# A change to a kernel

A Trainium2 kernel in raw Bass. Each change is traced through the code before it is run; then its result is given, and at the end why.

## The inputs

From the reference program:

~~~python
kernel_name = 'mk_decoder_preln_d2_seqx_r4_f2d535'
~~~

The reference program's inputs, by name, type and shape:

~~~text
x: float32 [8, 256, 256]
ctx_1024: float32 [8, 256, 256]
mask_SxS2_ik0: int32 [256, 256]
L0_attn_W_Q: float32 [256, 1024]
L0_attn_b_Q: float32 [1024]
L0_attn_W_K: float32 [256, 256]
L0_attn_b_K: float32 [256]
L0_attn_W_V: float32 [256, 256]
L0_attn_b_V: float32 [256]
L0_attn_sink_scalars: float32 [64]
L0_attn_v_nulls: float32 [4, 256]
L0_attn_W_O: float32 [4, 256, 256]
L0_attn_W_O_bias: float32 [4, 256]
L0_xattn_Wq: float32 [256, 256]
L0_xattn_bq: float32 [256]
L0_xattn_Wk: float32 [256, 256]
L0_xattn_bk: float32 [256]
L0_xattn_Wv: float32 [256, 256]
L0_xattn_bv: float32 [256]
L0_xattn_scale: float32 [1, 1, 256]
L0_ffn_Wq: float32 [16, 64, 256]
L0_ffn_Wk: float32 [16, 64, 256]
L0_ffn_Wv: float32 [8, 64, 256]
L0_ffn_Ws: float32 [16, 8, 256]
L0_ffn_Wd: float32 [16, 8, 256]
L0_ffn_Wo: float32 [8, 256, 64]
L1_attn_context: float32 [2, 512, 192]
L1_attn_Wq: float32 [256, 1024]
L1_attn_Wk: float32 [192, 1024]
L1_attn_Wv: float32 [192, 1024]
L1_attn_Wout: float32 [1024, 256]
L1_attn_bout: float32 [256]
L1_xattn_w_q: float32 [256, 1024]
L1_xattn_w_k: float32 [256, 1024]
L1_xattn_w_v: float32 [256, 1024]
L1_xattn_out_w: float32 [256, 1024]
L1_xattn_out_b: float32 [256]
L1_ffn_w_in: float32 [1024, 256]
L1_ffn_w_out: float32 [256, 512]
L1_ffn_w1: float32 [1024, 256]
L1_ffn_w2: float32 [8, 256, 512]
L1_ffn_wg: float32 [2, 256]
L1_ffn_we: float32 [8, 256]
L1_ffn_gb: float32 [2]
L1_ffn_eb: float32 [8]
~~~

## The kernel

This version passes the check below. Parts that the changes do not touch are left out, as marked.

~~~python
from contextlib import ExitStack
import math
import numpy as np
import concourse.bass as bass
# ... lines 5 to 10 stand in the diff
P = 128
B, T, D = 8, 256, 256
TILES = B * T // P
TT = T // P
CC = D // P
LN_EPS = 1e-5
class Scope:
    semaphores = None
    def __init__(self, nc, stack, prefix):
        self.nc, self.stack, self.prefix = nc, stack, prefix
    def sb(self, name, shape, dtype=F32):
        return self.stack.enter_context(self.nc.sbuf_tensor(f"{self.prefix}_{name}", shape, dtype))
    def sem(self, name):
        return (Scope.semaphores or self.stack).enter_context(self.nc.semaphore(f"{self.prefix}_{name}"))
    def sems(self, name, n):
        return [self.sem(f"{name}{i}") for i in range(n)]
class Steps:
    def __init__(self, eng, sem, base=0, per=None):
        self.eng, self.sem, self.base, self.per, self.n = eng, sem, base, per, 0
    def did(self, instruction):
        instruction.then_inc(self.sem, 1)
        self.n += 1
    def wait(self):
        self.eng.wait_ge(self.sem, self.base + self.n)
    def link(self, instruction):
        self.did(instruction)
        self.wait()
    def end(self):
        assert self.per is None or self.n == self.per, (self.n, self.per)
def alone(eng, sem, value, passed):
    eng.wait_ge(sem, value)
    eng.sem_inc(passed, 1)
def chunked(w):
    return w.rearrange("(k p) n -> p k n", p=P)
def over_partitions(v, n):
    return v.rearrange("(a n) -> a n", a=1).to_broadcast([P, n])
HERE, AHEAD, OLD = "new", "ahead", "old"
def wait(eng, sem, value):
    if not isinstance(value, int) or value > 0:
        eng.wait_ge(sem, value)
def wait_alone(eng, sem, value, passed):
    if not isinstance(value, int) or value > 0:
        alone(eng, sem, value, passed)
def over_batches(eng, body):
    body(-1, False, True, False)
    body(0, True, True, False)
    with eng.Fori(0, B - 2) as i:
        body(i + 1, True, True, True)
    body(B - 1, True, False, True)
    body(B, False, False, True)
def units(b, lag, new, old, count=16):
# ... lines 62 to 67 stand in the diff
        self.own, self.variance_ready, self.std_ready = s.sem("own"), s.sem("variance_ready"), s.sem("std_ready")
        self.normalised, self.transposed, self.copied = (s.sems(n, TT) for n in ("normalised", "transposed", "copied"))
def normalise(nc, norm, x_all, xnT_all, ident, psum, loads, loaded):
    with ExitStack() as stack:
        run = norm.runs
        norm.runs += 1
        b0 = run * B
        s = Scope(nc, stack, f"ln{run}")
        stats = s.sb("stats", [P, TILES, 6])
        mean_var = s.sb("mean_var", [P, TILES, 2])
        std = s.sb("std", [P, TILES])
        rstd = s.sb("rstd", [P, TILES])
        shift = s.sb("shift", [P, TILES])
        eps = s.sb("eps", [P, 1])
        xn = s.sb("xn", [P, TT, D])
        psT = psum[:, 0:TT, :].rearrange("p t (c n) -> p t c n", n=P)
        variance_ready, std_ready = norm.variance_ready, norm.std_ready
        normalised, transposed, copied = norm.normalised, norm.transposed, norm.copied
        block = stack.enter_context(nc.Block())
        @block.sync
        def _(sp):
            for dst, src in loads:
                sp.dma_start(dst, src).then_inc(loaded, 16)
        @block.vector
        def _(dve):
            step = Steps(dve, norm.own, run * (TILES + 3))
            step.did(dve.memset(eps[:], LN_EPS))
            for t in range(TILES):
                step.did(dve.bn_stats(stats[:, t, :], x_all[:, t, :]))
            step.wait()
            for t in range(TILES):
                ins = dve.bn_aggr(mean_var[:, t, :], stats[:, t, :])
            ins.then_inc(variance_ready, 1)
            dve.wait_ge(std_ready, run + 1)
            step.link(dve.reciprocal(rstd[:], std[:]))
            step.link(dve.scalar_tensor_tensor(shift[:], mean_var[:, :, 0], -1.0, rstd[:], ALU.mult, ALU.mult))
            with dve.Fori(0, B) as b:
                for t in range(TT):
                    dve.wait_ge(transposed[t], b0 + b)
                    tile = b * TT + t
                    dve.tensor_scalar(xn[:, t, :], x_all[:, bass.ds(tile, 1), :], rstd[:, bass.ds(tile, 1)],
                                      shift[:, bass.ds(tile, 1)], ALU.mult, ALU.add).then_inc(normalised[t], 1)
        @block.tensor
        def _(pe):
            with pe.Fori(0, B) as b:
                for t in range(TT):
                    pe.wait_ge(normalised[t], b0 + b + 1)
                    pe.wait_ge(copied[t], b0 + b)
# ... lines 116 to 119 left out
        def _(act):
            act.wait_ge(variance_ready, run + 1)
            act.activation(std[:], mean_var[:, :, 1], ACT.Sqrt, bias=eps[:, 0:1]).then_inc(std_ready, 1)
            with act.Fori(0, B) as b:
                for t in range(TT):
                    act.wait_ge(transposed[t], b0 + b + 1)
                    act.activation(xnT_all[:, bass.ds(b, 1), :, t * P:(t + 1) * P], psT[:, t, 0:CC, :],
                                   ACT.Copy).then_inc(copied[t], 1)
BR, NH, DH = 4, 16, 16
# ... lines 129 to 147 left out
def attention0(nc, norm, x_all, xnT_all, ident, psum, a):
    with ExitStack() as stack:
# ... lines 150 to 164 left out
        xnT = s.sb("xnT", [P, CC, T])
# ... lines 166 to 181 left out
        loaded, v_x_here = s.sem("loaded"), s.sem("v_x_here")
        projected, v_done, norm_done, turn_done, out_done = (
            s.sem(n) for n in ("projected", "v_done", "norm_done", "turn_done", "out_done"))
# ... lines 185 to 196 left out
        loads = [(wk[:], chunked(a["wk"])), (wks[:], chunked(a["wks"])), (wv[:], chunked(a["wv"])),
                 (wq[:], chunked(a["wq"])), (wqs[:], chunked(a["wqs"])), (wo[:], chunked(a["wo"])),
                 (bq[:], a["bq"]), (bk[:], a["bk"]), (bv[:], over_partitions(a["bv"], D)),
                 (rope[:], a["rope"]), (same_head[:], a["same_head"]), (head_mask[:], a["head_mask"]),
                 (sinks[:], over_partitions(a["sinks"], BR * NH)),
                 (vnull[:].rearrange("p r h d -> p (r h d)"), over_partitions(a["vnull"], BR * D)),
                 (bo[:].rearrange("p r d -> p (r d)"), over_partitions(a["bo"], BR * D))]
        normalise(nc, norm, x_all, xnT_all, ident, psum, loads, loaded)
        block = stack.enter_context(nc.Block())
        @block.sync
        def _(sp):
            with sp.Fori(0, B) as b:
                sp.wait_ge(v_done, b)
                sp.dma_start(xnT[:], xnT_all[:, bass.ds(b, 1), :, :]).then_inc(v_x_here, 16)
        @block.tensor
        def _(pe):
            pe.wait_ge(loaded, 16 * len(loads))
            def sum_half(b, unit, half):
# ... lines 215 to 221 left out
                lo = K1 + half * 256
                pe.matmul(psO[0:DH + 1, :].rearrange("p (r t) -> p r t", r=2)[:, :, P:T], v1[:, 1, u, :],
                          w[:, u % RING, lo:lo + 256].rearrange("p (r t) -> p r t", r=2), start=False, stop=True)\
                  .then_inc(summed, 1)
            def body(b, new, ahead, old):
# ... lines 227 to 231 left out
                def pass_through_spare(kind, i, when):
# ... lines 233 to 236 left out
                    if kind in "qk":
                        g = 0 if when == AHEAD else 1
                        lo = i * P if kind == "k" else (2 * i + g) * P
                        for v, weights in enumerate((wk, wks) if kind == "k" else (wq, wqs)):
                            for c in range(CC):
                                ins = pe.matmul(spare[:, v * T:(v + 1) * T], weights[:, c, lo:lo + P],
                                                xnT_all[:, bass.ds(bb, 1), c, :], start=(c == 0), stop=(c == CC - 1))
                        ins.then_inc(projected, 1)
                        spare_free = [(rot_made, rotations(b, kind, i, when) + 1)]
                    elif kind == "v":
                        pe.wait_ge(v_x_here, bb * 16 + 16)
                        for t in range(TT):
                            for c in range(CC):
                                ins = pe.matmul(spare[:, t * D:(t + 1) * D], xnT[:, c, t * P:(t + 1) * P], wv[:, c, :],
# ... lines 251 to 259 left out
                    elif kind == "regroup":
                        pe.wait_ge(sums_taken, (bb * NU + i // 2 * 4 + 4) * 2)
                        for k in range(4):
                            lo = i % 2 * 512 + k * P
                            ins = pe.transpose(spare[:, k * P:(k + 1) * P], sumT[:, i // 2 % 2, lo:lo + P], ident[:])
                        ins.then_inc(regrouped, 1)
                        spare_free = [(regroup_taken, bb * REGROUPS + i + 1)]
                    elif kind == "turn":
                        if i == 0:
                            pe.wait_ge(ctx_ready, bb * 4 + 4)
                        for k in range(4):
                            lo = 8 * (4 * (i % 2) + k)
                            ins = pe.transpose(spare[:, k * P:(k + 1) * P],
                                               ctxn[:, i // 2, lo:lo + 8, :].rearrange("p h d -> p (h d)"), ident[:])
# ... lines 274 to 281 left out
                for j, summed_unit in enumerate(units(b, SUM_LAG, new, old)):
# ... lines 283 to 304 left out
        def _(act):
            act.preload_act_table_set("natural_log_exp_and_others")
            act.wait_ge(consts, 1)
            def body(b, new, ahead, old):
                exists = {HERE: new, AHEAD: ahead, OLD: old}
                def take_turned(kind, i, when):
                    if kind == "turn":
                        act.wait_ge(turn_done, (b - 1) * 4 + i + 1)
                        wait(act, out_done, b - 1)
                        act.activation(ctxT[:, i // 2, 4 * (i % 2):4 * (i % 2) + 4, :],
                                       spare.rearrange("p (k n) -> p k n", k=4), ACT.Copy).then_inc(turn_taken, 1)
# ... lines 316 to 342 left out
        def _(pool):
# ... lines 344 to 350 left out
            def body(b, new, ahead, old):
                softplus_units = list(units(b, SOFTPLUS_LAG, new, old))
                for j in range(NU):
                    if softplus_units[j]:
                        u, n = softplus_units[j]
                        alone(pool, softplus_done, n + 1, passed)
                        for part in (w[:, u % RING, 0:K1].rearrange("p (r t) -> p r t", r=BR)[:, :, 0:P],
                                     w[:, u % RING, K1:UNIT].rearrange("p (r t) -> p r t", r=BR)):
                            ins = pool.affine_select(out=part, in_=part, compare_op=ALU.is_ge, fill=0.0, base=0,
# ... lines 360 to 391 left out
                    for kind, i, when in SPARE[j]:
                        if kind == "regroup" and i % 2 and (new if when == HERE else old):
# ... lines 394 to 396 left out
                            heads = slice(4 * q4, 4 * q4 + 4)
# ... lines 398 to 417 left out
        def _(dve):
            dve.wait_ge(loaded, 16 * len(loads))
# ... lines 420 to 431 left out
            def take_from_spare(b, kind, i, when):
                bb = b + 1 if when == AHEAD else b
                if kind in "qk":
# ... lines 435 to 437 left out
                    dve.wait_ge(projected, r + 1)
# ... lines 439 to 453 left out
                elif kind == "regroup":
                    bb = b if when == HERE else b - 1
                    q4 = i // 2
                    heads = slice(4 * q4, 4 * q4 + 4)
# ... lines 458 to 480 left out
            def body(b, new, ahead, old):
                exists = {HERE: new, AHEAD: ahead, OLD: old}
                below_sink, summed_units = list(units(b, THRESHOLD_LAG, new, old)), list(units(b, SUM_LAG, new, old))
                def take_sums(unit, half):
# ... lines 485 to 489 left out
                    lo = 32 * (u % 4)
                    dve.tensor_copy(sumT[lo:lo + DH + 1, u // 4 % 2, half * 512:(half + 1) * 512], psO[0:DH + 1, :])\
                       .then_inc(sums_taken, 1)
                def threshold(unit, branches):
                    u, n = unit
                    dve.wait_ge(silu_done, n + 1)
                    for r in branches:
                        for part in (w[:, u % RING, r * T:(r + 1) * T], w[:, u % RING, K1 + r * P:K1 + (r + 1) * P]):
                            ins = dve.scalar_tensor_tensor(part, part, sinks[:, r * NH + u:r * NH + u + 1], part,
# ... lines 499 to 526 left out
def linear_attention(nc, norm, x_all, xnT_all, ident, psum, a):
    with ExitStack() as stack:
# ... lines 529 to 535 left out
        xnT, ctxT = s.sb("xnT", [P, CC, T]), s.sb("ctxT", [P, CC, T])
# ... lines 537 to 544 left out
        loaded, x_here, ctx_here = s.sem("loaded"), s.sem("x_here"), s.sem("ctx_here")
        consts, own_dve, own_setup = s.sem("consts"), s.sem("own_dve"), s.sem("own_setup")
        projected, taken, features_raw = s.sem("projected"), s.sem("taken"), s.sem("features_raw")
# ... lines 548 to 552 left out
        loads = [(wq[:], chunked(a["wq"])), (wk[:], chunked(a["wk"])), (wv[:], chunked(a["wv"])),
                 (bq[:], over_partitions(a["bq"], D)), (bk[:], over_partitions(a["bk"], D)),
                 (bv[:], over_partitions(a["bv"], D)), (inv_scale[:], over_partitions(a["scale"], D)),
                 (same_head[:], a["same_head"]), (head_mask[:], a["head_mask"])]
        normalise(nc, norm, x_all, xnT_all, ident, psum, loads, loaded)
        block = stack.enter_context(nc.Block())
        @block.sync
        def _(sp):
            with sp.Fori(0, B) as b:
                sp.wait_ge(projected, b * 3)
                sp.dma_start(xnT[:], xnT_all[:, bass.ds(b, 1), :, :]).then_inc(x_here, 16)
                sp.dma_start(ctxT[:], a["ctxT"][bass.ds(b * D, D), :].rearrange("(k p) n -> p k n", p=P))\
                  .then_inc(ctx_here, 16)
        @block.tensor
        def _(pe):
            pe.wait_ge(loaded, 16 * len(loads))
            with pe.Fori(0, B) as b:
                pe.wait_ge(x_here, b * 16 + 16)
                pe.wait_ge(ctx_here, b * 16 + 16)
                pe.wait_ge(out_taken, b)
                for n, (src, weights) in enumerate(((ctxT, wk), (xnT, wq), (ctxT, wv))):
# ... lines 574 to 577 left out
                    ins.then_inc(projected, 1)
# ... lines 579 to 597 left out
        def _(act):
# ... lines 599 to 604 left out
            with act.Fori(0, B) as b:
# ... lines 606 to 617 left out
                act.activation(qT[:], psum[:, 4, :].rearrange("p (c t) -> p c t", c=CC), ACT.Copy).then_inc(qT_ready, 1)
        @block.vector
        def _(dve):
            dve.wait_ge(loaded, 16 * len(loads))
# ... lines 622 to 627 left out
            with dve.Fori(0, B) as b:
# ... lines 629 to 631 left out
                dve.wait_ge(projected, b * 3 + 1)
# ... lines 633 to 635 left out
                dve.wait_ge(projected, b * 3 + 2)
# ... lines 637 to 640 left out
                dve.wait_ge(projected, b * 3 + 3)
# ... lines 642 to 656 left out
                for c in range(CC):
                    lo = c * (P + 1)
                    dve.tensor_tensor(kv[:, c, 0:P], psum[:, 3, lo:lo + P], same_head[:], ALU.mult)
                    ins = dve.tensor_tensor(kv[:, c, P:KVW], psum[:, 3, lo + P:lo + P + 1].to_broadcast([P, HEADS_IN_CHUNK]),
# ... lines 661 to 707 left out
def switch_attention(nc, norm, x_all, xnT_all, ident, psum, a):
    with ExitStack() as stack:
# ... lines 710 to 717 left out
        loaded = s.sem("loaded")
        loads = [(wg[:], chunked(a["wg"])), (wv[:], chunked(a["wv"])), (rev[:], over_partitions(a["rev"], 8)),
                 (wq[:], chunked(a["wq"])), (wk[:], chunked(a["wk"])), (wo[:], chunked(a["wo"]))]
        normalise(nc, norm, x_all, xnT_all, ident, psum, loads, loaded)
        xnT = s.sb("xnT", [P, CC, T])
# ... lines 723 to 726 left out
        gates_x_here, projected, gates_taken, values_taken, sig_ready, own_gates, chosen = (
            s.sem(n) for n in ("gates_x_here", "projected", "gates_taken", "values_taken", "sig_ready", "own_gates",
# ... lines 729 to 751 left out
        def _(sp):
            with sp.Fori(0, B) as b:
                sp.wait_ge(projected, b * 3)
                sp.dma_start(xnT[:], xnT_all[:, bass.ds(b, 1), :, :]).then_inc(gates_x_here, 16)
            with sp.Fori(0, B) as b:
                sp.wait_ge(chosen, b + 1)
                sp.wait_ge(values_taken, b + 1)
                sp.wait_ge(v_ready, b * SH // MIX_HEADS)
                sp.dma_start(pv[:].rearrange("p t e d -> p t (e d)"), pv_all[:, bass.ds(b * TT, TT), :])\
                  .then_inc(mix_here, 16)
                sp.dma_start(mix[:].rearrange("p t h e -> p t (h e)"), mix_all[:, bass.ds(b * TT, TT), :])\
                  .then_inc(mix_here, 16)
        @block.gpsimd
        def _(pool):
# ... lines 766 to 794 left out
        def _(pe):
            pe.wait_ge(loaded, 16 * len(loads))
            with pe.Fori(0, B) as b:
                pe.wait_ge(gates_x_here, b * 16 + 16)
                pe.wait_ge(gates_taken, b)
                for t in range(TT):
                    for c in range(CC):
                        ins = pe.matmul(psum[:, 0, t * D:(t + 1) * D], xnT[:, c, t * P:(t + 1) * P], wg[:, c, :],
                                        start=(c == 0), stop=(c == CC - 1))
                ins.then_inc(projected, 1)
                pe.wait_ge(values_taken, b)
                for t in range(TT):
                    for c in range(CC):
                        ins = pe.matmul(psum[:, 1 + t, :], xnT[:, c, t * P:(t + 1) * P], wv[:, c, :],
                                        start=(c == 0), stop=(c == CC - 1))
                    ins.then_inc(projected, 1)
            pe.wait_ge(gates_taken, B)
            pe.wait_ge(values_taken, B)
            def beside_head(b, kind, i, when):
                bb = b + {HERE: 0, AHEAD: 1, OLD: -1}[when]
                if kind == "qk":
                    w = (wq, wk)[i % 2]
                    wait(pe, qk_taken, bb * QK_ITEMS + i)
                    for j in range(2):
                        lo = (i // 2 * 2 + j) * P
                        for c in range(CC):
                            ins = pe.matmul(beside[:, j * T:(j + 1) * T], w[:, c, lo:lo + P],
# ... lines 822 to 839 left out
            def body(b, new, ahead, old):
                exists = {HERE: new, AHEAD: ahead, OLD: old}
                turning, valuing = list(units(b, 1, new, old)), list(units(b, 2, new, old))
                for j in range(SH):
# ... lines 844 to 868 left out
                    if turning[j]:
# ... lines 870 to 872 left out
                        for half in range(TT):
                            for t in range(TT):
                                lo = half * T + t * P
                                ins = pe.transpose(psum[:, 4 + k % 2, lo:lo + P],
# ... lines 877 to 880 left out
        def _(act):
            with act.Fori(0, B) as b:
                act.wait_ge(projected, b * 3 + 1)
# ... lines 884 to 886 left out
                act.wait_ge(projected, b * 3 + 3)
                act.activation(pv_all[:, bass.ds(b * TT, TT), :], psum[:, 1:1 + TT, :], ACT.Copy)\
                   .then_inc(values_taken, 1)
            def body(b, new, ahead, old):
                exists = {HERE: new, AHEAD: ahead, OLD: old}
                turning = list(units(b, 1, new, old))
                for j in range(SH):
# ... lines 894 to 901 left out
                    for kind, i, when in SW_BESIDE.get(j, []):
# ... lines 903 to 905 left out
                        if kind == "qk":
                            act.wait_ge(qk_ready, bb * QK_ITEMS + i + 1)
                            m = i // 2
                            act.activation((qT, kT)[i % 2][:, 2 * m:2 * m + 2, :], beside.rearrange("p (j t) -> p j t", j=2),
                                           ACT.Copy, scale=(SDH ** -0.5 if i % 2 == 0 else 1.0)).then_inc(qk_taken, 1)
                        elif kind == "turn":
                            act.wait_ge(u_turned, bb * TT + i + 1)
                            act.activation(uT[:, i], ending.rearrange("p (k n) -> p k n", k=KO), ACT.Copy).then_inc(uT_ready, 1)
                    if turning[j]:
# ... lines 915 to 917 left out
                        act.activation(turned_w[:, k % 2], psum[:, 4 + k % 2, :].rearrange("p (j t) -> p j t", j=TT),
                                       ACT.Copy).then_inc(turned_taken, 1)
                    if old and j == 2:
                        act.wait_ge(added, b * (SH - 1))
                        wait(act, u_turned, (b - 1) * TT)
                        act.activation(u_b[:], u[:].rearrange("p t e d -> p t (e d)"), ACT.Copy).then_inc(u_copied, 1)
            over_batches(act, body)
        @block.vector
        def _(dve):
            dve.wait_ge(loaded, 16 * len(loads))
            with dve.Fori(0, B) as b:
# ... lines 929 to 931 left out
                dve.wait_ge(projected, b * 3 + 1)
# ... lines 933 to 983 left out
def turn_and_project(pe, psum, ident, o, oT, w, turned, turned_taken, out_ready, b, chunks):
    for t in range(TT):
        for g in range(chunks // 4):
            for i in range(4):
                lo = (4 * g + i) * P
                ins = pe.transpose(psum[:, 2 * t + g, i * P:(i + 1) * P], o[:, t, lo:lo + P], ident[:])
# ... lines 990 to 996 left out
def take_turned_output(act, psum, oT, turned, turned_taken, b):
    for n in range(4):
        act.wait_ge(turned, b * 4 + n + 1)
        act.activation(oT[:, n // 2, 4 * (n % 2):4 * (n % 2) + 4, :], psum[:, n, :].rearrange("p (k n) -> p k n", n=P),
                       ACT.Copy).then_inc(turned_taken, 1)
AH, AD = 8, 128
# ... lines 1003 to 1005 left out
def attention1(nc, norm, x_all, xnT_all, ident, psum, a):
    with ExitStack() as stack:
# ... lines 1008 to 1013 left out
        xnT, qT = s.sb("xnT", [P, CC, T]), s.sb("qT", [P, AH, T])
# ... lines 1015 to 1019 left out
        loaded, x_here = s.sem("loaded"), s.sem("x_here")
# ... lines 1021 to 1027 left out
        loads = []
        for dst, src in ((ctxT, a["ctxT"]), (wk, a["wk"]), (wv, a["wv"])):
            loads += [(dst[:, 0, :], src[0:P, :]), (dst[0:CTX - P, 1, :], src[P:CTX, :])]
        loads += [(wq[:], chunked(a["wq"])), (wo[:], chunked(a["wo"])), (bo[:], over_partitions(a["bo"], D))]
        normalise(nc, norm, x_all, xnT_all, ident, psum, loads, loaded)
        block = stack.enter_context(nc.Block())
        HALF = KEYS // 2
        parts = [("k", h, half) for h in range(AH) for half in range(2)] + \
                [("v", st, half) for st in range(KB) for half in range(2)]
        @block.sync
        def _(sp):
            with sp.Fori(0, B) as b:
                sp.wait_ge(q_ready, b * 4)
                sp.dma_start(xnT[:], xnT_all[:, bass.ds(b, 1), :, :]).then_inc(x_here, 16)
        @block.tensor
        def _(pe):
            pe.wait_ge(loaded, 16 * len(loads))
            for n, (kind, i, half) in enumerate(parts):
                if n >= 8:
                    pe.wait_ge((kv_act, kv_dve)[n % 2], (n - 8) // 2 + 1)
                for c, rows in enumerate((P, CTX - P)):
# ... lines 1049 to 1055 left out
            pe.wait_ge(kv_act, len(parts) // 2)
            pe.wait_ge(kv_dve, len(parts) // 2)
            with pe.Fori(0, B) as b:
                S0 = b * U
                pe.wait_ge(x_here, b * 16 + 16)
                pe.wait_ge(out_taken, b)
                for m in range(AH // 2):
                    if m >= 2:
                        pe.wait_ge(q_taken, b * 4 + m - 1)
                    for j in range(2):
                        for c in range(CC):
                            lo = (2 * m + j) * AD
                            ins = pe.matmul(psum[:, 6 + m % 2, j * T:(j + 1) * T], wq[:, c, lo:lo + AD], xnT[:, c, :],
                                            start=(c == 0), stop=(c == CC - 1))
                    ins.then_inc(q_ready, 1)
                for what, k in scores_softmax_value_order(U):
# ... lines 1072 to 1081 left out
                    elif what == "turn":
                        pe.wait_ge(exp_done, S0 + k + 1)
                        for half in range(2):
                            pe.wait_ge(half_taken[half], S0 + k)
                            for j in range(4):
                                lo = half * HALF + j * P
                                ins = pe.transpose(psum[:, 4 + half, j * P:(j + 1) * P], weights[k % 2][:, lo:lo + P],
# ... lines 1089 to 1101 left out
        def take_context(eng, n, copy, done):
            kind, i, half = parts[n]
# ... lines 1104 to 1107 left out
        def _(act):
            for n in range(0, len(parts), 2):
                take_context(act, n, lambda out, in_: act.activation(out, in_, ACT.Copy), kv_act)
            with act.Fori(0, B) as b:
                S0 = b * U
                for m in range(AH // 2):
                    act.wait_ge(q_ready, b * 4 + m + 1)
                    act.activation(qT[:, 2 * m:2 * m + 2, :], psum[:, 6 + m % 2, :].rearrange("p (j t) -> p j t", j=2),
                                   ACT.Copy, scale=SHARPEN * AD ** -0.5).then_inc(q_taken, 1)
# ... lines 1117 to 1122 left out
                def take_half(k):
# ... lines 1124 to 1126 left out
                    act.activation(turned_w[k % 2][:, HALF:KEYS], psum[:, 5, :], ACT.Copy).then_inc(half_taken[1], 1)
# ... lines 1128 to 1134 left out
        def _(dve):
            for n in range(1, len(parts), 2):
# ... lines 1137 to 1178 left out
def cross_attention1(nc, norm, x_all, xnT_all, ident, psum, a):
    with ExitStack() as stack:
# ... lines 1181 to 1183 left out
        HALF = HD // 2
# ... lines 1185 to 1193 left out
        loaded, ctx_here, own_setup, passed = (s.sem(n) for n in ("loaded", "ctx_here", "own_setup", "passed"))
# ... lines 1195 to 1200 left out
        loads = [(wv[:], chunked(a["wv"])), (wq[:], chunked(a["wq"])), (wk[:], chunked(a["wk"])),
                 (wo[:], chunked(a["wo"])), (bo[:], over_partitions(a["bo"], D)), (mask_i[:], chunked(a["mask"]))]
        normalise(nc, norm, x_all, xnT_all, ident, psum, loads, loaded)
# ... lines 1204 to 1207 left out
        def _(sp):
            with sp.Fori(0, B) as b:
                sp.wait_ge(v_ready, b * V)
                sp.dma_start(ctxT[:], a["ctxT"][bass.ds(b * D, D), :].rearrange("(k p) n -> p k n", p=P))\
                  .then_inc(ctx_here, 16)
        @block.tensor
        def _(pe):
            pe.wait_ge(loaded, 16 * len(loads))
            free = None
            def beside_head(b, kind, i, when):
# ... lines 1218 to 1222 left out
                if kind == "qk":
                    if i % 2:
                        pe.wait_ge(ctx_here, bb * 16 + 16)
                    for j in range(2):
                        lo = (i // 2 * 2 + j) * P
                        for c in range(CC):
                            src = ctxT[:, c, :] if i % 2 else xnT_all[:, bass.ds(bb, 1), c, :]
                            ins = pe.matmul(beside[:, j * T:(j + 1) * T], (wq, wk)[i % 2][:, c, lo:lo + P], src,
# ... lines 1231 to 1241 left out
                elif kind == "turn":
# ... lines 1243 to 1247 left out
                    for k in range(4):
                        lo = (4 * half + k) * P
                        ins = pe.transpose(ending[:, k * P:(k + 1) * P], o[:, t, lo:lo + P], ident[:])
# ... lines 1251 to 1258 left out
            def body(b, new, ahead, old):
# ... lines 1260 to 1263 left out
                for j in range(CH):
# ... lines 1265 to 1289 left out
                    if turning[j]:
# ... lines 1291 to 1293 left out
                        for half in range(TT):
                            for t in range(TT):
                                lo = half * T + t * P
                                ins = pe.transpose(psum[:, 4 + k % 2, lo:lo + P],
# ... lines 1298 to 1301 left out
        def _(act):
            def body(b, new, ahead, old):
                exists = {HERE: new, AHEAD: ahead, OLD: old}
                turning = list(units(b, 1, new, old))
                for j in range(CH):
# ... lines 1307 to 1314 left out
                    for kind, i, when in CROSS_BESIDE.get(j, []):
# ... lines 1316 to 1318 left out
                        if kind == "qk":
                            act.wait_ge(qk_ready, bb * QK + i + 1)
                            m = i // 2
                            act.activation((qT, kT)[i % 2][:, 2 * m:2 * m + 2, :], beside.rearrange("p (j t) -> p j t", j=2),
                                           ACT.Copy, scale=(CD ** -0.5 if i % 2 == 0 else 1.0)).then_inc(qk_taken, 1)
                        elif kind == "turn":
                            act.wait_ge(o_turned, bb * TURNS + i + 1)
                            t, half = i % 2, i // 2
                            act.activation(oT[:, t, 4 * half:4 * half + 4, :], ending.rearrange("p (k n) -> p k n", k=4),
                                           ACT.Copy).then_inc(oT_ready, 1)
                    if turning[j]:
# ... lines 1330 to 1332 left out
                        act.activation(turned_w[:, k % 2], psum[:, 4 + k % 2, :].rearrange("p (j t) -> p j t", j=TT),
                                       ACT.Copy).then_inc(turned_taken, 1)
            over_batches(act, body)
        @block.vector
        def _(dve):
            dve.wait_ge(loaded, 16 * len(loads))
            step = Steps(dve, own_setup)
            step.link(dve.tensor_copy(mask[:], mask_i[:]))
            step.link(dve.tensor_scalar(mask[:], mask[:], 0.0, MASKED, ALU.is_equal, ALU.mult))
            def body(b, new, ahead, old):
                exists = {HERE: new, AHEAD: ahead, OLD: old}
                finishing = list(units(b, 3, new, old))
                for j in range(CH):
                    n = b * CH + j
                    if new:
                        wait(dve, exp_done, n - 1)
                        alone(dve, scored, n + 1, passed)
                        for t in range(TT):
                            ins = dve.tensor_tensor_reduce(masked_s[:, j % 2, t, :], psum[:, 6 + j % 2, t * T:(t + 1) * T],
                                                           mask[:, t, :], 1.0, -3e38, ALU.add, ALU.max, rowmax[:, j, t:t + 1])
                        ins.then_inc(maxed, 1)
                        dve.wait_ge(maxed, n + 1)
                        dve.tensor_scalar(negmax[:, j, :], rowmax[:, j, :], -1.0, None, ALU.mult).then_inc(max_ready, 1)
                    if finishing[j]:
                        k, n = finishing[j]
                        bb = b if j >= 3 else b - 1
                        dve.wait_ge(exp_done, n + 1)
                        dve.reciprocal(sums[:, k, :], sums[:, k, :]).then_inc(inverted, 1)
                        dve.wait_ge(summed, n + 1)
                        dve.wait_ge(inverted, n + 1)
                        if k % 8 == 0:
                            wait(dve, o_turned, (bb - 1) * TURNS + k // 4 + 2)
                        dve.tensor_tensor(o[:, :, k * CD:(k + 1) * CD],
                                          psum[:, k % 2, 0:TT * CD].rearrange("p (t d) -> p t d", t=TT),
                                          sums[:, k, :].unsqueeze(2).to_broadcast([P, TT, CD]), ALU.mult).then_inc(head_taken, 1)
                    for kind, i, when in CROSS_BESIDE.get(j, []):
                        if exists[when] and kind == "v":
                            bb = b + batch_of[when]
                            t, half = i % 2, i // 2
                            dve.wait_ge(v_ready, bb * V + i + 1)
                            dve.tensor_copy(v[:, t, half * HALF:(half + 1) * HALF], beside).then_inc(v_taken, 1)
                    if old:
                        x_b = x_all[:, bass.ds((b - 1) * TT, TT), :]
                    if old and j == 5:
                        dve.tensor_tensor(x_b, x_b, bo[:].unsqueeze(1).to_broadcast([P, TT, D]), ALU.add).then_inc(x_biased, 1)
                    if old and j == 8:
                        dve.wait_ge(out_ready, b)
                        dve.wait_ge(x_biased, b)
                        dve.tensor_tensor(x_b, ending.rearrange("p (t d) -> p t d", t=TT), x_b, ALU.add).then_inc(out_taken, 1)
            over_batches(dve, body)
HID, NE, NGR = 512, 8, 2
PER_GROUP = NE // NGR
def experts(nc, norm, x_all, xnT_all, ident, psum, a):
    with ExitStack() as stack:
        s = Scope(nc, stack, "f1")
        KH = HID // P
        w_in, w1 = s.sb("w_in", [P, CC, 2 * HID]), s.sb("w1", [P, CC, 2 * HID])
        w_out, w2 = s.sb("w_out", [P, KH, D]), s.sb("w2", [P, KH, NE * D])
        wg = s.sb("wg", [P, CC, NGR + NE])
# ... lines 1392 to 1398 stand in the diff
        chosen_group, group_p = s.sb("chosen_group", [P, TT, NGR]), s.sb("group_p", [P, TT])
        p, mask, eq, rest = (s.sb(n, [P, TT, NE]) for n in ("p", "mask", "eq", "rest"))
        red = s.sb("red", [P, TT])
        acc = s.sb("acc", [P, TT, D])
        loaded, x_here, projected, silu_done, hidden_taken = (
            s.sem(n) for n in ("loaded", "x_here", "projected", "silu_done", "hidden_taken"))
        gates_ready, shifted, exp_done, own = s.sem("gates_ready"), s.sem("shifted"), s.sem("exp_done"), s.sem("own")
        routed_ready, routed_taken = s.sem("routed_ready"), s.sem("routed_taken")
        loads = [(wg[:], chunked(a["wg"])), (w_in[:], chunked(a["w_in"])), (w1[:], chunked(a["w1"])),
                 (w_out[:], chunked(a["w_out"])), (w2[:], chunked(a["w2"])), (bg[:], over_partitions(a["bg"], NGR + NE)),
                 (rev[:], over_partitions(a["rev"], NE))]
# ... lines 1410 to 1420 stand in the diff
            pe.wait_ge(loaded, 16 * len(loads))
            with pe.Fori(0, B) as b:
                pe.wait_ge(x_here, b * 16 + 16)
                pe.wait_ge(shifted, b)
                for t in range(TT):
                    for c in range(CC):
                        ins = pe.matmul(psum[:, 7, t * 16:t * 16 + NGR + NE], xnT[:, c, t * P:(t + 1) * P], wg[:, c, :],
# ... lines 1428 to 1435 stand in the diff
                        pe.wait_ge(hidden_taken, b * NHID)
# ... lines 1437 to 1444 stand in the diff
                        n = t * NR + r
                        if n >= 4:
# ... lines 1447 to 1467 stand in the diff
                    act.wait_ge(projected, b * NHID + n + 1)
# ... lines 1469 to 1478 stand in the diff
                dve.wait_ge(routed_taken, b * TT * NR)
                dve.wait_ge(gates_ready, b + 1)
                step.link(dve.tensor_tensor(logits[:], psum[:, 7, 0:TT * 16].rearrange("p (t n) -> p t n", t=TT)[:, :, 0:NGR + NE],
                                            bg[:].unsqueeze(1).to_broadcast([P, TT, NGR + NE]), ALU.add))
                by_group = lambda v: v[:, :, NGR:NGR + NE].rearrange("p t (g e) -> p t g e", g=NGR)
                step.did(dve.tensor_reduce(top[:, :, 0], logits[:, :, 0:NGR], AX.X, ALU.max))
                step.link(dve.tensor_reduce(top[:, :, 1:1 + NGR], by_group(logits), AX.X, ALU.max))
                dve.tensor_tensor(logits[:, :, 0:NGR], logits[:, :, 0:NGR], top[:, :, 0:1].to_broadcast([P, TT, NGR]), ALU.subtract)
# ... lines 1487 to 1496 stand in the diff
                step.link(dve.reciprocal(total[:], total[:]))
                step.link(dve.tensor_tensor(expd[:, :, 0:NGR], expd[:, :, 0:NGR], total[:, :, 0:1].to_broadcast([P, TT, NGR]), ALU.mult))
                step.did(dve.tensor_tensor(chosen_group[:, :, 0], expd[:, :, 0], expd[:, :, 1], ALU.is_ge))
                step.link(dve.tensor_tensor(chosen_group[:, :, 1], expd[:, :, 1], expd[:, :, 0], ALU.is_gt))
                step.link(dve.tensor_reduce(group_p[:], expd[:, :, 0:NGR], AX.X, ALU.max))
                step.link(dve.tensor_tensor(chosen_group[:], chosen_group[:], group_p[:].unsqueeze(2).to_broadcast([P, TT, NGR]),
                                            ALU.mult))
                p4 = p[:].rearrange("p t (g e) -> p t g e", g=NGR)
                step.link(dve.tensor_tensor(p4, by_group(expd), total[:, :, 1:1 + NGR].unsqueeze(3).to_broadcast(
                    [P, TT, NGR, PER_GROUP]), ALU.mult))
                step.link(dve.tensor_tensor(p4, p4, chosen_group[:].unsqueeze(3).to_broadcast([P, TT, NGR, PER_GROUP]),
                                            ALU.mult))
                top2(dve, step, p[:], mask[:], (eq[:], rest[:]), red[:], rev[:], TT)
                step.link(dve.tensor_tensor(p[:], p[:], mask[:], ALU.mult))
                for t in range(TT):
                    R0 = (b * TT + t) * NR
                    x_t = x_all[:, bass.ds(b * TT + t, 1), :].rearrange("p a d -> p (a d)")
                    for r in range(NR):
                        bank = psum[:, (t * NR + r) % 4, :]
                        dve.wait_ge(routed_ready, R0 + r + 1)
                        if r == 0:
                            dve.tensor_tensor(acc[:, t, :], bank[:, 0:D], x_t, ALU.add).then_inc(routed_taken, 1)
                            continue
                        for half in range(2):
                            e = 2 * (r - 1) + half
                            dve.wait_ge(routed_taken, R0 + r) if half == 0 else step.wait()
                            ins = dve.scalar_tensor_tensor(x_t if e == NE - 1 else acc[:, t, :], bank[:, half * D:(half + 1) * D],
                                                           p[:, t, e:e + 1], acc[:, t, :], ALU.mult, ALU.add)
                            if half == 0:
                                step.did(ins)
                        ins.then_inc(routed_taken, 1)
                step.end()
STAGES = (("a0", attention0), ("x0", linear_attention), ("f0", switch_attention),
          ("a1", attention1), ("x1", cross_attention1), ("f1", experts))
def build(nc, inputs, out):
    with ExitStack() as stack:
        Scope.semaphores = stack
        s = Scope(nc, stack, "all")
        x_all = s.sb("x_all", [P, TILES, D])
        xnT_all = s.sb("xnT_all", [P, B, CC, T])
        ident = s.sb("ident", [P, P])
        psum = stack.enter_context(nc.psum_tensor("psum", [P, 8, 512], F32))
        x_loaded, stored = s.sem("x_loaded"), s.sem("stored")
        norm = Norm(Scope(nc, stack, "ln"))
        with nc.Block() as block:
            @block.sync
            def _(sp):
                sp.dma_start(ident[:], inputs["ident"]).then_inc(x_loaded, 16)
                sp.dma_start(x_all[:], inputs["x"].rearrange("b (t p) d -> p (b t) d", p=P)).then_inc(x_loaded, 16)
                sp.wait_ge(x_loaded, 32)
        for prefix, stage in STAGES:
            own = {k[len(prefix) + 1:]: v for k, v in inputs.items() if k.startswith(prefix + "_")}
            stage(nc, norm, x_all, xnT_all, ident, psum, own)
        with nc.Block() as block:
            @block.sync
            def _(sp):
                sp.dma_start(out.rearrange("b (t p) d -> p (b t) d", p=P), x_all[:]).then_inc(stored, 16)
                sp.wait_ge(stored, 16)
# ... lines 1555 to 1564 left out
def _layouts(n):
    half = DH // 2
    plain = np.concatenate([np.arange(0, DH, 2), np.arange(1, DH, 2)])
    swapped = np.roll(plain, half)
    cols = {v: (np.arange(BR * NH)[:, None] * DH + p[None, :]).ravel() for v, p in (("", plain), ("s", swapped))}
    out = {"ident": np.eye(P, dtype=np.float32), "x": n["x"]}
    W, bias = n["L0_attn_W_Q"], n["L0_attn_b_Q"]
    out["a0_wq"], out["a0_wqs"] = W[:, cols[""]], W[:, cols["s"]]
    out["a0_bq"] = np.stack([bias[cols[v]].reshape(8, P).T for v in ("", "s")], axis=1)
    W, bias = n["L0_attn_W_K"], n["L0_attn_b_K"]
    out["a0_wk"], out["a0_wks"] = W[:, cols[""][:D]], W[:, cols["s"][:D]]
    out["a0_bk"] = np.stack([bias[cols[v][:D]].reshape(CC, P).T for v in ("", "s")], axis=1)
# ... lines 1577 to 1602 left out
    out["f1_w2"] = n["L1_ffn_w2"].transpose(2, 0, 1).reshape(HID, NE * D)
# ... lines 1604 to 1607 left out
def kernel(**inputs):
# ... lines 1609 to 1612 left out
    for name, value in _layouts({k: np.asarray(v) for k, v in inputs.items()}).items():
        value = np.ascontiguousarray(value)
        arrays[f"in_{name}"] = value
        tensors[name] = nc.dram_tensor(f"in_{name}", value.shape, mybir.dt.from_np(value.dtype), kind="ExternalInput").ap()
# ... lines 1617 to 1619 left out
~~~

## The check

Each version is built for the chip and then run in the instruction-level simulator with its race detector on. The run must end, and the outputs must be finite and agree with the reference within bounds. A version can fail by a data race, a semaphore race, a deadlock, NaN or inf, wrong values, a read of memory that it has not written, or a refusal by the build. The simulator fills memory that was never written with NaN and refuses most reads of bytes that still belong to an earlier tile.

## Change 1, to the kernel above

~~~diff
--- before.py
+++ after.py
@@ -5,6 +5,7 @@
 from concourse import mybir
 F32 = mybir.dt.float32
 I32 = mybir.dt.int32
+F32R = mybir.dt.float32r
 ALU = mybir.AluOpType
 ACT = mybir.ActivationFunctionType
 AX = mybir.AxisListType
@@ -62,6 +63,10 @@
     for j in range(count):
         v = j - lag
         yield (v % count, b * count + v) if (new if v >= 0 else old) else None
+def split_product(pe, out, lhsT, rhs, start, stop):
+    pe.matmul(out, lhsT[0], rhs[0], start=start, stop=False)
+    pe.matmul(out, lhsT[0], rhs[1], start=False, stop=False)
+    return pe.matmul(out, lhsT[1], rhs[0], start=False, stop=stop)
 class Norm:
     def __init__(self, s):
         self.runs = 0
@@ -1392,7 +1397,14 @@
         bg, rev = s.sb("bg", [P, NGR + NE]), s.sb("rev", [P, NE])
         xnT = s.sb("xnT", [P, CC, T])
         silu = s.sb("silu", [P, 2, T])
-        hidden = s.sb("hidden", [P, 2, KH, T])
+        hidden = s.sb("hidden", [P, 4, T])
+        pair = lambda name, shape: tuple(s.sb(f"{name}_{part}", [P] + shape, F32R) for part in ("hi", "lo"))
+        split = [(w, pair(name, shape)) for w, name, shape in (
+            (w_in, "w_in", [CC, 2 * HID]), (w1, "w1", [CC, 2 * HID]), (w_out, "w_out", [KH, D]), (w2, "w2", [KH, NE * D]))]
+        hidden_hi, hidden_lo = pair("hidden", [2, KH, T])
+        xnT_hi, xnT_lo = pair("xnT", [CC, T])
+        parts = lambda halves, *at: tuple(half[at] for half in halves)
+        high, low = s.sem("high"), s.sem("low")
         logits, top = s.sb("logits", [P, TT, NGR + NE]), s.sb("top", [P, TT, 1 + NGR])
         expd = s.sb("expd", [P, TT, NGR + NE])
         total = s.sb("total", [P, TT, 1 + NGR])
@@ -1410,11 +1422,15 @@
         normalise(nc, norm, x_all, xnT_all, ident, psum, loads, loaded)
         block = stack.enter_context(nc.Block())
         NHID = 2 * KH
+        WS = len(split)
+        x_split = lambda b: WS + b * (1 + NHID) + 1
+        hidden_split = lambda b, n: x_split(b) + n + 1
         NR = NE // 2 + 1
         @block.sync
         def _(sp):
             with sp.Fori(0, B) as b:
                 sp.wait_ge(projected, b * NHID)
+                sp.wait_ge(low, b * (1 + NHID))
                 sp.dma_start(xnT[:], xnT_all[:, bass.ds(b, 1), :, :]).then_inc(x_here, 16)
         @block.tensor
         def _(pe):
@@ -1428,8 +1444,11 @@
                                         start=(c == 0), stop=(c == CC - 1))
                 ins.then_inc(gates_ready, 1)
                 for n in range(NHID):
-                    w, j = (w_in, w1)[n // KH], n % KH
+                    j = n % KH
+                    w = split[n // KH][1]
                     bank = psum[:, 4 + n % 3, :]
+                    if n == 0:
+                        pe.wait_ge(low, x_split(b))
                     if n >= 3:
                         pe.wait_ge(hidden_taken, b * NHID + n - 2)
                     else:
@@ -1437,8 +1456,9 @@
                     for part in range(2):
                         lo = part * HID + j * P
                         for c in range(CC):
-                            ins = pe.matmul(bank[:, part * T:(part + 1) * T], w[:, c, lo:lo + P], xnT[:, c, :],
-                                            start=(c == 0), stop=(c == CC - 1))
+                            ins = split_product(pe, bank[:, part * T:(part + 1) * T],
+                                                parts(w, slice(None), c, slice(lo, lo + P)),
+                                                (xnT_hi[:, c, :], xnT_lo[:, c, :]), c == 0, c == CC - 1)
                     ins.then_inc(projected, 1)
                 for t in range(TT):
                     for r in range(NR):
@@ -1447,21 +1467,25 @@
                             pe.wait_ge(routed_taken, b * TT * NR + n - 3)
                         else:
                             pe.wait_ge(routed_taken, b * TT * NR)
-                        if n == 0:
-                            pe.wait_ge(hidden_taken, b * NHID + KH)
-                        if n == 1:
-                            pe.wait_ge(hidden_taken, b * NHID + NHID)
+                        if n < 2:
+                            pe.wait_ge(low, hidden_split(b, (n + 1) * KH - 1))
                         for k in range(KH):
-                            if r == 0:
-                                ins = pe.matmul(psum[:, n % 4, 0:D], hidden[:, 0, k, t * P:(t + 1) * P], w_out[:, k, :],
-                                                start=(k == 0), stop=(k == KH - 1))
-                            else:
-                                ins = pe.matmul(psum[:, n % 4, :], hidden[:, 1, k, t * P:(t + 1) * P],
-                                                w2[:, k, (r - 1) * 512:r * 512], start=(k == 0), stop=(k == KH - 1))
+                            cols = slice(0, D) if r == 0 else slice((r - 1) * 512, r * 512)
+                            ins = split_product(pe, psum[:, n % 4, 0:D if r == 0 else 512],
+                                                parts((hidden_hi, hidden_lo), slice(None), min(r, 1), k, slice(t * P, (t + 1) * P)),
+                                                parts(split[2 + min(r, 1)][1], slice(None), k, cols), k == 0, k == KH - 1)
                         ins.then_inc(routed_ready, 1)
         @block.scalar
         def _(act):
+            act.wait_ge(loaded, 16 * len(loads))
+            def round_hidden(b, n):
+                act.wait_ge(hidden_taken, b * NHID + n + 1)
+                act.activation(hidden_hi[:, n // KH, n % KH, :], hidden[:, n % 4, :], ACT.Copy).then_inc(high, 1)
+            for w, (hi, lo) in split:
+                act.activation(hi[:], w[:], ACT.Copy).then_inc(high, 1)
             with act.Fori(0, B) as b:
+                act.wait_ge(x_here, b * 16 + 16)
+                act.activation(xnT_hi[:], xnT[:], ACT.Copy).then_inc(high, 1)
                 act.wait_ge(shifted, b + 1)
                 act.activation(expd[:], logits[:], ACT.Exp).then_inc(exp_done, 1)
                 for n in range(NHID):
@@ -1469,10 +1493,18 @@
                     if n >= 2:
                         act.wait_ge(hidden_taken, b * NHID + n - 1)
                     act.activation(silu[:, n % 2, :], psum[:, 4 + n % 3, 0:T], ACT.Silu).then_inc(silu_done, 1)
+                    if n >= 1:
+                        round_hidden(b, n - 1)
+                round_hidden(b, NHID - 1)
         @block.vector
         def _(dve):
             dve.wait_ge(loaded, 16 * len(loads))
+            for n, (w, (hi, lo)) in enumerate(split):
+                dve.wait_ge(high, n + 1)
+                dve.tensor_tensor(lo[:], w[:], hi[:].bitcast(F32), ALU.subtract).then_inc(low, 1)
             with dve.Fori(0, B) as b:
+                dve.wait_ge(high, x_split(b))
+                dve.tensor_tensor(xnT_lo[:], xnT[:], xnT_hi[:].bitcast(F32), ALU.subtract).then_inc(low, 1)
                 per = 14 + TOP2_STEPS + TT * NE // 2
                 step = Steps(dve, own, b * per, per)
                 step.wait()
@@ -1487,10 +1519,18 @@
                 dve.tensor_tensor(by_group(logits), by_group(logits),
                                   top[:, :, 1:1 + NGR].unsqueeze(3).to_broadcast([P, TT, NGR, PER_GROUP]),
                                   ALU.subtract).then_inc(shifted, 1)
+                def hidden_rest(b, n):
+                    dve.wait_ge(high, hidden_split(b, n))
+                    dve.tensor_tensor(hidden_lo[:, n // KH, n % KH, :], hidden[:, n % 4, :],
+                                      hidden_hi[:, n // KH, n % KH, :].bitcast(F32), ALU.subtract).then_inc(low, 1)
                 for n in range(NHID):
                     dve.wait_ge(silu_done, b * NHID + n + 1)
-                    dve.tensor_tensor(hidden[:, n // KH, n % KH, :], silu[:, n % 2, :], psum[:, 4 + n % 3, T:2 * T],
+                    dve.tensor_tensor(hidden[:, n % 4, :], silu[:, n % 2, :], psum[:, 4 + n % 3, T:2 * T],
                                       ALU.mult).then_inc(hidden_taken, 1)
+                    if n >= 2:
+                        hidden_rest(b, n - 2)
+                hidden_rest(b, NHID - 2)
+                hidden_rest(b, NHID - 1)
                 dve.wait_ge(exp_done, b + 1)
                 step.did(dve.tensor_reduce(total[:, :, 0], expd[:, :, 0:NGR], AX.X, ALU.add))
                 step.link(dve.tensor_reduce(total[:, :, 1:1 + NGR], by_group(expd), AX.X, ALU.add))
~~~

### Trace

1. The diff in order.
- `F32R` and `split_product` are added: three matmuls per product, hi·hi, hi·lo and lo·hi.
- `hidden` shrinks to `[P, 4, T]`. F32R hi/lo pairs appear for four weights, hidden and xnT, with semaphores `high` and `low`.
- `WS`, `x_split` and `hidden_split` are added, and sync gains a wait on `low`.
- The PE hidden loop uses split operands and waits on `low` at n == 0.
- In the PE routed loop, two `hidden_taken` waits become `low` waits.
- Scalar gains the `loaded` wait, weight rounding, xnT rounding and `round_hidden`.
- Vector gains the weight and xnT remainders, the 4-slot hidden ring and `hidden_rest`.

2. Names and first writes. Scalar writes each weight's hi after `act.wait_ge(loaded, 16 * len(loads))`. Vector writes lo after `high` reaches 1, 2, 3, 4. Both fill their buffers completely. PE first reads them after `pe.wait_ge(low, x_split(b))`, which is 5 at b = 0: four weight remainders and one xnT remainder. One engine increments each semaphore, Vector for `low` and Scalar for `high`, so counts rise in queue order. Every hi precedes its lo.

3. Counts per batch. There is one xnT split and NHID = 8 hidden splits, so 9 per batch after 4. `x_split` is 5 at b = 0, 32 at b = 3 and 68 at b = 7. `hidden_split(0, 0)` is 6 and `hidden_split(0, 7)` is 13; the next `x_split(1)` is 14. The final count is 4 + 72 = 76. No wait exceeds what is produced before it.

4. Can the sync DMA overwrite `xnT` too early? It waits `low >= 9b`. The last Vector read of batch b-1's `xnT` brings `low` to 9(b-1) + 5 = 9b - 4, so 9b covers it. That Vector read followed Scalar's read through `high`. PE's plain gate matmuls on `xnT` come before the hidden matmuls, and `projected >= 8b` covers them, since matmuls complete in program order by the Trainium skill's TensorE page. At b = 1, `low` reaches 9 after hidden remainder 3, which does not need batch 1's data. No cycle forms.

5. Can `xnT_hi` or `xnT_lo` be replaced while PE reads it? The next Scalar write waits on `x_here`, behind `projected >= 8(b+1)`, so all eight hidden products are finished. Vector's lo write waits on that Scalar write. Closed.

6. Hidden ring, first trips. Vector at n = 0 writes slot 0; at n = 1, slot 1; at n = 2, slot 2 and then `hidden_rest(0)`, which needs `high >= 6`. Scalar issues silu 0, silu 1 and `round_hidden(0)`; the last needs `hidden_taken >= 1`, already given. At n = 4 Vector rewrites slot 0. Its last Scalar reader, round 0, completed before `hidden_rest(0)` could pass `high`; its Vector reader was issued at n = 2. The Trainium skill's VectorE page says the next op does not start until the pipe empties, so the earlier read is over. The tail, n = 7, runs rest 5, then 6 and 7; round 7 needs `hidden_taken >= 8`, given at n = 7.

7. Does Vector read its own write too soon? The chain Vector `hidden_taken`, Scalar wait, `high`, Vector wait carries the producer's completion. The same chain covers `hidden_hi`. Silu slots keep the old wait, `hidden_taken >= b*8 + n - 1`, so silu n follows hidden n-2. Neither engine waits on a later item of the other.

8. Removed PE waits. n = 0 waits `hidden_split(b, 3)`, covering items 0 to 3 used with `w_out`; n = 1 waits `hidden_split(b, 7)`, covering the group used with `w2`. A `low` increment implies the matching hi write. PSUM banks 4 to 6 are still released through `hidden_taken` in the hidden loop, where both branches remain.

9. Can batch b+1 overwrite `hidden_hi` under PE's routed matmuls? Scalar waits for batch b+1's `hidden_taken`, which Vector posts only after every `routed_ready` of batch b. `hidden_lo` is behind the same Vector queue. Closed.

10. PSUM flags. In `split_product` only the first matmul carries `start`, and only at c == 0 or k == 0. Each half-bank's group finishes before the other half begins, so clearing bits harms no open sum. Output widths are 256 or 512 fp32 columns, within one bank. Both matmul operands are F32R. The omitted lo·lo term is of second order, and routing still uses plain gates.

11. Space, bytes per partition. Original weights 8192 + 8192 + 4096 + 32768 = 53248; pairs 106496; `x_all`, `xnT_all`, `ident` 33280. xnT, silu, hidden, hidden pair, xnT pair and acc are 2048 + 2048 + 4096 + 16384 + 4096 + 2048 = 30720. Small tensors are near 650 and normalise's scratch 2756. The sum is about 227150. The Trainium skill's SBUF page gives 224 KiB active, 229376, and about 208 KiB, 212992, after the SWDGE scratch. The total fits the first by about 2.2 KB and exceeds the second by about 14 KB. The constructor lines that fix the scratch are left out; every printed DMA is issued from sync, which needs no SWDGE ring. An eight-slot `hidden` would give 231246, above even the full size, so the ring of four matches a budget of the full 224 KiB.

12. Weighing. Synchronisation closes everywhere; the riskiest new access is the rewrite of hidden slot n % 4, closed by `dve.wait_ge(high, hidden_split(b, n))`. The open danger is space: a reserved scratch would make the build refuse. With nothing printed that reserves it, the forecast is a pass with real doubt.

Verdict before the run: it passes the check (chance of passing: 60 in 100).

### Result

The version was refused by the build.

~~~text
AssertionError: ran out of SBUF while allocating tensor f1_hidden_lo (dt.float32r[128, 2, 4, 256]); need 8192B, have 3232B (base=226112, top=229344)
  line 1404, in experts: hidden_hi, hidden_lo = pair("hidden", [2, KH, T])
  line 1401, in <lambda>: pair = lambda name, shape: tuple(s.sb(f"{name}_{part}", [P] + shape, F32R) for part in ("hi", "lo"))
  line 1401, in <genexpr>: pair = lambda name, shape: tuple(s.sb(f"{name}_{part}", [P] + shape, F32R) for part in ("hi", "lo"))
  line 23, in sb: return self.stack.enter_context(self.nc.sbuf_tensor(f"{self.prefix}_{name}", shape, dtype))
~~~

## Trying a fix

Step 11 found the 14 KB excess over 212992. At base=226112, f1_hidden_lo needs 8192B of the 3232B left; the printed allocations leave about 16 KiB of that base unaccounted. A repair must release the 53248 raw-weight bytes, dead after splitting, before the hidden and xnT pairs are allocated.

~~~diff
--- before.py
+++ after.py
@@ -1392,6 +1392,4 @@
         s = Scope(nc, stack, "f1")
         KH = HID // P
-        w_in, w1 = s.sb("w_in", [P, CC, 2 * HID]), s.sb("w1", [P, CC, 2 * HID])
-        w_out, w2 = s.sb("w_out", [P, KH, D]), s.sb("w2", [P, KH, NE * D])
         wg = s.sb("wg", [P, CC, NGR + NE])
         bg, rev = s.sb("bg", [P, NGR + NE]), s.sb("rev", [P, NE])
@@ -1400,8 +1398,6 @@
         hidden = s.sb("hidden", [P, 4, T])
         pair = lambda name, shape: tuple(s.sb(f"{name}_{part}", [P] + shape, F32R) for part in ("hi", "lo"))
-        split = [(w, pair(name, shape)) for w, name, shape in (
-            (w_in, "w_in", [CC, 2 * HID]), (w1, "w1", [CC, 2 * HID]), (w_out, "w_out", [KH, D]), (w2, "w2", [KH, NE * D]))]
-        hidden_hi, hidden_lo = pair("hidden", [2, KH, T])
-        xnT_hi, xnT_lo = pair("xnT", [CC, T])
+        shapes = (("w_in", [CC, 2 * HID]), ("w1", [CC, 2 * HID]), ("w_out", [KH, D]), ("w2", [KH, NE * D]))
+        weight_pairs = [pair(name, shape) for name, shape in shapes]
         parts = lambda halves, *at: tuple(half[at] for half in halves)
         high, low = s.sem("high"), s.sem("low")
@@ -1417,8 +1413,27 @@
         gates_ready, shifted, exp_done, own = s.sem("gates_ready"), s.sem("shifted"), s.sem("exp_done"), s.sem("own")
         routed_ready, routed_taken = s.sem("routed_ready"), s.sem("routed_taken")
+        raw_stack = stack.enter_context(ExitStack())
+        raw = Scope(nc, raw_stack, "f1")
+        w_in, w1, w_out, w2 = (raw.sb(name, [P] + shape) for name, shape in shapes)
+        split = list(zip((w_in, w1, w_out, w2), weight_pairs))
         loads = [(wg[:], chunked(a["wg"])), (w_in[:], chunked(a["w_in"])), (w1[:], chunked(a["w1"])),
                  (w_out[:], chunked(a["w_out"])), (w2[:], chunked(a["w2"])), (bg[:], over_partitions(a["bg"], NGR + NE)),
                  (rev[:], over_partitions(a["rev"], NE))]
         normalise(nc, norm, x_all, xnT_all, ident, psum, loads, loaded)
+        with nc.Block() as rounding:
+            @rounding.scalar
+            def _(act):
+                act.wait_ge(loaded, 16 * len(loads))
+                for w, (hi, lo) in split:
+                    act.activation(hi[:], w[:], ACT.Copy).then_inc(high, 1)
+            @rounding.vector
+            def _(dve):
+                dve.wait_ge(loaded, 16 * len(loads))
+                for n, (w, (hi, lo)) in enumerate(split):
+                    dve.wait_ge(high, n + 1)
+                    dve.tensor_tensor(lo[:], w[:], hi[:].bitcast(F32), ALU.subtract).then_inc(low, 1)
+        raw_stack.close()
+        hidden_hi, hidden_lo = pair("hidden", [2, KH, T])
+        xnT_hi, xnT_lo = pair("xnT", [CC, T])
         block = stack.enter_context(nc.Block())
         NHID = 2 * KH
@@ -1482,6 +1497,4 @@
                 act.wait_ge(hidden_taken, b * NHID + n + 1)
                 act.activation(hidden_hi[:, n // KH, n % KH, :], hidden[:, n % 4, :], ACT.Copy).then_inc(high, 1)
-            for w, (hi, lo) in split:
-                act.activation(hi[:], w[:], ACT.Copy).then_inc(high, 1)
             with act.Fori(0, B) as b:
                 act.wait_ge(x_here, b * 16 + 16)
@@ -1500,7 +1513,4 @@
         def _(dve):
             dve.wait_ge(loaded, 16 * len(loads))
-            for n, (w, (hi, lo)) in enumerate(split):
-                dve.wait_ge(high, n + 1)
-                dve.tensor_tensor(lo[:], w[:], hi[:].bitcast(F32), ALU.subtract).then_inc(low, 1)
             with dve.Fori(0, B) as b:
                 dve.wait_ge(high, x_split(b))
~~~

The first peak, with raw weights and normalise's scratch, is about 223400 of 229344. Closing `raw_stack` leaves room for both late pairs, ending near 188000. `high` and `low` still reach 4 before the loop, so its counts stand. The new risk is reuse of the raw bytes across the `rounding` block's end, an order the kernel already relies on after `normalise`. F32R operands were never reached by the build and may hide a second fault. Chance of passing: 80 in 100.

The patched version failed with a data race.

~~~text
RaceCondition: Single-core race (core 0)
WRITE(f1_hidden) without proper synchronization with prior op READ(f1_hidden) which is DVE instruction #4663, but this WRITE is only synchronized with DVE instructions through #4662.
Prior Instruction I-11833 : DVE TensorTensor wait:S[f1_high]>=R[DVE_tmp_11830] out=[dt.float32r@f1_hidden_lo_set:[[2048, 128], [1, 256]]] in=[dt.float32@f1_hidden_set:[[1024, 128], [1, 256]], dt.float32@f1_hidden_hi_set:[[2048, 128], [1, 256]]] op=AluOpType.subtract  update:S[f1_low]++1
Current Instruction I-11845 : DVE TensorTensor wait:S[f1_silu_done]>=R[DVE_tmp_11842] out=[dt.float32@f1_hidden_set:[[1024, 128], [1, 256]]] in=[dt.float32@f1_silu_set:[[512, 128], [1, 256]], dt.float32@psum_set+2816:[[4096, 128], [1, 256]]] op=AluOpType.mult  update:S[f1_hidden_taken]++1
~~~

### A second try, on top of the first

The first fault is gone: the build finished, and a race it hid now shows. Instruction I-11833 is `hidden_rest(b, 0)`, reading slot 0 of `f1_hidden` as #4663. I-11845 writes slot 0 and reads psum+2816, bank 5 from column 256, so it is item 4. Its only relevant chain is `silu_done`: before silu 4 Scalar waited for `hidden_taken` of item 2, which is #4662, just ahead of the read. Queue order is not completion, so step 6's appeal to the pipe drain fails. The cause is the change's `hidden[:, n % 4, :]` ring. Items 4 to 7 each need the completion of remainder n - 4, posted on `low`. Items 0 to 3 of a later batch have it through PE's `low` wait and `routed_ready`, so only n >= 4 needs a wait.

~~~diff
--- before.py
+++ after.py
@@ -1536,4 +1536,6 @@
                 for n in range(NHID):
                     dve.wait_ge(silu_done, b * NHID + n + 1)
+                    if n >= 4:
+                        dve.wait_ge(low, hidden_split(b, n - 4))
                     dve.tensor_tensor(hidden[:, n % 4, :], silu[:, n % 2, :], psum[:, 4 + n % 3, T:2 * T],
                                       ALU.mult).then_inc(hidden_taken, 1)
~~~

`hidden_split(b, n - 4)` is exactly the `low` count after remainder n - 4, which Vector issued two items earlier, so no wait is ahead of its producer and no cycle forms. The uncounted remainder n - 3 increments after the counted one. Space and totals stay as they were. The other reused buffers, both xnT parts and both hidden parts, are ordered through `low`, `x_here` or `routed_ready`. What remains is a race later in the run or a value bound missed. Chance of passing: 87 in 100.

The patched version passed the check.

The run confirms that the weights, split before the late pairs are allocated, leave enough space, and that the `low` wait orders the slot rewrite; the patched version was not run on a chip. The patch cures both faults. It gives up the overlap of weight splitting with the first `xnT` load and gate matmuls. The first try's "must release the 53248 raw-weight bytes" is too strong: the shortage was about 14.4 KB.

## Why change 1 failed

In raw Bass every tensor of a stage counts until its stack closes, and here the total may not pass the reported `top`. Unpatched, all the tensors would end near 243700, about 14.4 KB too far. That figure counts from the reported base, which holds about 16 KiB beyond the printed allocations; the lines that build `nc` are left out, so that this is the page's reserve is inferred from its size. Before the change there were no pairs. The second rule, which the race detector enforces, is that a rewrite needs the earlier read's completion, even on one engine. Before the change only PE read the eight `hidden` slots, and they were rewritten only after `routed_ready`.

On a chip. The build refuses this version, so no program exists and nothing reaches a chip.

The trace in hindsight. Step 11 went wrong. Its sum, "about 227150", was sound for the printed tensors, and it noted that this "exceeds the second by about 14 KB". It then dropped the 208 KiB figure because "every printed DMA is issued from sync, which needs no SWDGE ring". That assumed, unchecked, that the reserve depends on which queue a kernel uses; the SBUF page subtracts it per partition without that condition. The remark that four slots match "a budget of the full 224 KiB" inferred the limit from the change's own design.

Step 12 then called a computed overflow mere doubt, and "nothing printed that reserves it" ignored the page cited a step before. It also named the rewrite of slot n % 4 as the riskiest access and called it closed by the wait on `high`. That wait covers Scalar's read of the slot, not Vector's own, so "Synchronisation closes everywhere" was false.

Step 6 leaned on the pipe emptying for that Vector write after a Vector read. The VectorE page adds that a next op which is not held starts earlier and calls the gap no data-visibility fence. Once the space fault was gone, the first try's run reported this very pair as a race, and the patched version passed with a wait on `low` there.

To carry over. When a change adds split copies of resident weights, sum the live SBUF bytes against about 208 KiB per partition on trn2, not 224 KiB, even if every printed DMA is issued from the sync queue. A sum over that limit is a forecast of refusal. When it also shrinks a buffer to a ring, look for a wait, or a chain of waits, that orders each slot's rewrite after the completion of its last read, on the same engine too.
